# A change to a kernel

A Trainium2 kernel in Tile for eight cores. Each change is traced through the code before it is run; then its result is given, and at the end why.

## The inputs

From the reference program:

~~~python
kernel_name = 'mk_adaln_d1_jaxref_r4_b88a9c'
~~~

The reference program's inputs, by name, type and shape, before any split over the cores:

~~~text
L0_attn_x: bfloat16 [8, 512, 256]
L0_attn_in_proj_w: bfloat16 [1024, 256]
L0_attn_conv_w: bfloat16 [512, 4]
L0_attn_conv_b: bfloat16 [512]
L0_attn_x_proj_w: bfloat16 [48, 512]
L0_attn_dt_proj_w: bfloat16 [512, 16]
L0_attn_dt_proj_b: bfloat16 [512]
L0_attn_A_log: bfloat16 [512, 16]
L0_attn_D: bfloat16 [512]
L0_attn_out_proj_w: bfloat16 [256, 512]
L0_attn_ln1_w: bfloat16 [256]
L0_attn_ln1_b: bfloat16 [256]
L0_attn_ffn_w1: bfloat16 [512, 256]
L0_attn_ffn_b1: bfloat16 [512]
L0_attn_ffn_w2: bfloat16 [256, 512]
L0_attn_ffn_b2: bfloat16 [256]
L0_attn_ln2_w: bfloat16 [256]
L0_attn_ln2_b: bfloat16 [256]
L0_ffn_gate_w: bfloat16 [256, 8]
L0_ffn_gate_b: bfloat16 [8]
L0_ffn_w1: bfloat16 [8, 256, 1024]
L0_ffn_b1: bfloat16 [8, 1024]
L0_ffn_w2: bfloat16 [8, 1024, 256]
L0_ffn_b2: bfloat16 [8, 256]
L0_c: bfloat16 [8, 256]
L0_wmod: bfloat16 [256, 1536]
~~~

## The kernel

This version passes the check below. Parts that the changes do not touch are left out, as marked.

~~~python
from contextlib import ExitStack
import concourse.tile as tile
from concourse import bass, mybir
AF = mybir.ActivationFunctionType
ALU = mybir.AluOpType
F32 = mybir.dt.float32
BF = mybir.dt.bfloat16
I32 = mybir.dt.int32
ET = mybir.EngineType
P = 128
L = 512
DM = 256
DI = 512
DS = 16
NE = 8
FF = 1024
CH = [(0, 256), (256, 256)]
STEP = 512
HC = 256
def input_shard_spec():
    ax = ("core_a", "core_b", "hbm")
    return {"L0_attn_x": (ax, None, None), "L0_c": (ax, None)}
def kernel(tc, ins, outs):
# ... lines 24 to 31 left out
    act, vec, pool, pe, sp = nc.scalar, nc.vector, nc.gpsimd, nc.tensor, nc.sync
    def rows(ap):
        return ap.rearrange("(r f) -> r f", f=P)
    with tc.sbuf_pool(name="const", bufs=1) as cp, \
         tc.tile_pool(name="dram", bufs=1, space=bass.MemoryType.DRAM) as dp, \
# ... lines 37 to 43 left out
        def pre(shape=(P, 512), dt=F32):
            return ppps.tile(list(shape), dt, name="pre", tag="pre")
        x_sb = [cp.tile([P, 2, DM], BF, name=f"x_sb{i}") for i in range(2)]
        cT = pp.tile([P, 2], BF, name="cT")
        wmA = pp.tile([P, 2, 512], BF, name="wmA")
        inw = pp.tile([P, 4, DM], BF, name="inw")
        inz = pp.tile([P, 4, DM], BF, name="inz")
        convw = pp.tile([P, 16], BF, name="convw")
        vecA = pp.tile([8, P], BF, name="vecA")
        vecB = pp.tile([12, P], BF, name="vecB")
        xpw = pp.tile([48, DI], BF, name="xpw")
        dtw = pp.tile([P, 4, DS], BF, name="dtw")
        alog = pp.tile([P, 4, DS], BF, name="alog")
        gatew = cp.tile([P, 2, NE], BF, name="gatew")
        gateb = cp.tile([P, NE], BF, name="gateb")
        fb2 = cp.tile([P, DM], BF, name="fb2")
        fb2r = cp.tile([1, DM], BF, name="fb2r")
        b1s = cp.tile([P, FF], BF, name="b1s")
        b2s = cp.tile([P, DM], BF, name="b2s")
        w1 = cp.tile([P, NE, 2, FF], BF, name="w1")
        w2 = cp.tile([P, NE, 8, DM], BF, name="w2")
        ident = cp.tile([P, P], BF, name="ident")
        e0 = cp.tile([P, P], BF, name="e0")
        ones = cp.tile([P, P], BF, name="ones")
        upper = cp.tile([P, P], BF, name="upper")
        iota1 = cp.tile([P, P], BF, name="iota1")
        sel = cp.tile([P, NE, P], BF, name="sel")
        maskT = cp.tile([P, P], BF, name="maskT")
        heT = [cp.tile([P, 8, P], BF, name=f"heT{i}") for i in range(2)]
        hg = [cp.tile([P, 2, P], BF, name=f"hg{i}") for i in range(2)]
        dA = [cp.tile([P, STEP], F32, name=f"dA{i}") for i in range(6)]
        nhalf = pp.tile([P, 2], F32, name="nhalf")
        st0 = pp.tile([P, 4, 6], F32, name="st0")
        mv0 = pp.tile([P, 4, 2], F32, name="mv0")
        rs0 = pp.tile([P, 2, 2], F32, name="rs0")
        xh = pp.tile([P, 4, DM], BF, name="xh")
        vTA = cp.tile([P, 8], F32, name="vTA")
        vTB = cp.tile([P, 12], F32, name="vTB")
        b30 = cp.tile([P, 4], F32, name="b30")
        c30 = cp.tile([P, 1], F32, name="c30")
        ci = cp.tile([1, 4], I32, name="ci")
        yTs = [cp.tile([P, 2, P], BF, name=f"yTs{i}") for i in range(2)]
        eps = cp.tile([P, 2], F32, name="eps")
        b99 = cp.tile([P, 4], F32, name="b99")
        b1c = cp.tile([P, 4], BF, name="b1c")
        sc_bf = cp.tile([P, 2], BF, name="sc_bf")
        modA = pp.tile([P, 4], F32, name="modA")
        hT = [cp.tile([P, L], BF, name=f"hT{k}") for k in range(2)]
        dconv = pp.tile([P, 16, P], BF, name="dconv")
        WxT = pp.tile([P, 2, DI], BF, name="WxT")
        WzT = pp.tile([P, 2, DI], BF, name="WzT")
        xpT = pp.tile([P, 4, 48], BF, name="xpT")
        dtT = cp.tile([DS, DI], BF, name="dtT")
        xr = [pp.tile([P, L + 4], BF, name=f"xr{b}") for b in range(4)]
        xsT = [cp.tile([P, 4, HC], BF, name=f"xsT{c}") for c in range(2)]
        xdT = [cp.tile([48, HC], BF, name=f"xdT{c}") for c in range(2)]
        ygT = [cp.tile([P, L], BF, name=f"ygT{b}") for b in range(4)]
        cdram = dp.tile([DS, L], BF, name="cdram")
        CB = cp.tile([P, 2, DS, HC], BF, name="CB", tag="CB")
        Btok = [cp.tile([P, 2, DS], F32, name=f"Btok{c}") for c in range(2)]
        diagB = [[cp.tile([P, 8, P], BF, name=f"diagB{s}{h}") for h in range(2)] for s in range(4)]
        A = cp.tile([P, 4, DS], F32, name="A")
        dt = [[cp.tile([P, HC], F32, name=f"dt{c}{b}") for b in range(4)] for c in range(2)]
        uT = [[cp.tile([P, 2, P], BF, name=f"uT{c}{b}") for b in range(4)] for c in range(2)]
        diagD = cp.tile([P, 4, P], BF, name="diagD")
        outT = cp.tile([P, 4, DM], BF, name="outT")
        w1T = cp.tile([P, 2, DI], BF, name="w1T")
        w2T = cp.tile([P, 4, DM], BF, name="w2T")
        RT = cp.tile([P, 2, DM], BF, name="RT")
        G = cp.tile([P, DM], F32, name="G")
        gbr = cp.tile([P, DM], F32, name="gbr")
        cb1 = cp.tile([P, DM], F32, name="cb1")
        sbr = cp.tile([P, DM], F32, name="sbr")
        xB = cp.tile([P, 4, DM], F32, name="xB")
        hl = [cp.tile([P, DS], F32, name=f"hl{b}") for b in range(4)]
        outst = cp.tile([P, 4, DM], BF, name="outst")
        VB = {"D": 0, "ln1_w": 4, "ln1_b": 6, "ffn_b1": 8}
        def vcol(nm, i):
            if nm in VB:
                return vTB[:, VB[nm] + i:VB[nm] + i + 1]
            j = {"conv_b": 0, "dt_proj_b": 4}[nm] + i
            return vTA[:, j:j + 1]
        def cs(c):
            return slice(c * HC, (c + 1) * HC)
# ... lines 128 to 148 left out
        for b in range(4):
            pool.memset(xr[b][:, 0:3], 0.0)
        for tl in (gateb, fb2, b1s, b2s, e0, sel, maskT):
            vec.memset(tl[:], 0.0)
        for i in range(6):
            vec.memset(dA[i][:].rearrange("p (a t) -> p a t", t=P)[:, :, 0:1], 0.0)
# ... lines 155 to 161 left out
        def warmup(n):
            for _ in range(n):
                pe.matmul(out=warm[:], lhsT=ident[:], rhs=ident[:].unsqueeze(1).to_broadcast([P, 4, P]),
                          start=True, stop=True)
# ... lines 166 to 191 left out
        def trw(dst, src_, k, eng):
            pw = pre((P, DI), BF)
            for b in range(4):
                pe.transpose(out=pw[:, b * P:(b + 1) * P], in_=src_[:, b, k * P:(k + 1) * P], identity=ident[:])
            (eng.copy if eng is act else eng.tensor_copy)(out=dst[:, k, :], in_=pw[:])
        trw(WxT, inw, 0, act)
        trw(WxT, inw, 1, act)
        def mk_hT(c):
            pt = [pre((P, HC), BF) for _ in range(2)]
            for s in range(2):
                for k in range(2):
                    pe.transpose(out=pt[k][:, s * P:(s + 1) * P], in_=xh[:, 2 * c + s, k * P:(k + 1) * P], identity=ident[:])
            vec.tensor_scalar(out=hT[0][:, cs(c)], in0=pt[0][:], scalar1=modA[:, 0:1], scalar2=modA[:, 2:3],
                              op0=ALU.mult, op1=ALU.add)
            act.activation(out=hT[1][:, cs(c)], in_=pt[1][:], func=AF.Identity, scale=modA[:, 1:2], bias=modA[:, 3:4])
        def in_x(c):
            for b in range(4):
                px = pre((P, HC))
                for k in range(2):
                    pe.matmul(out=px[:], lhsT=WxT[:, k, b * P:(b + 1) * P], rhs=hT[k][:, cs(c)],
                              start=(k == 0), stop=(k == 1))
                if b % 2:
                    act.copy(out=xr[b][:, 3 + c * HC:3 + (c + 1) * HC], in_=px[:])
                else:
                    vec.tensor_copy(out=xr[b][:, 3 + c * HC:3 + (c + 1) * HC], in_=px[:])
        def conv(c):
            for b in range(4):
                px = pre((P, HC))
                for t in range(4):
                    pe.matmul(out=px[:], lhsT=dconv[:, 4 * b + t, :], rhs=xr[b][:, c * HC + t:(c + 1) * HC + t],
                              start=(t == 0), stop=(t == 3))
                act.activation(out=xsT[c][:, b, :], in_=px[:], func=AF.Silu, bias=vcol("conv_b", b))
# ... lines 224 to 238 left out
        def mk_diagB(s, h):
            pool.affine_select(out=diagB[s][h][:],
                               in_=Btok[s // 2][:, s % 2, 8 * h:8 * h + 8].unsqueeze(2).to_broadcast([P, 8, P]),
                               compare_op=ALU.is_equal, fill=0.0, base=0, pattern=[[0, 8], [-1, P]],
                               channel_multiplier=1)
# ... lines 244 to 249 left out
        vec.tensor_copy(out=vTA[:], in_=pvA[:])
# ... lines 251 to 255 left out
        vec.tensor_copy(out=xpT[:], in_=pxp[:])
# ... lines 257 to 269 left out
        vec.tensor_scalar(out=b30[:], in0=vTA[:, 4:8], scalar1=-1.0, scalar2=30.0, op0=ALU.mult, op1=ALU.add)
# ... lines 271 to 273 left out
        vec.tensor_copy(out=dtT[:], in_=pdt[:])
        act.activation(out=A[:], in_=alog[:], func=AF.Exp)
        vec.tensor_scalar(out=A[:], in0=A[:], scalar1=-1.0, scalar2=None, op0=ALU.mult)
        def dt_path(alloc, wk, c, b, fast=False):
            pd = alloc((P, HC))
            pe.matmul(out=pd[:], lhsT=dtT[:, b * P:(b + 1) * P], rhs=xdT[c][0:DS, :], start=True, stop=True)
            m = wk.tile([P, HC], F32, name="spm", bufs=1)
            act.activation(out=m[:], in_=pd[:], func=AF.Relu, scale=-1.0, bias=b30[:, b:b + 1])
            act.activation(out=m[:], in_=m[:], func=AF.Exp, scale=-1.0, bias=c30[:, 0:1])
            act.activation(out=m[:], in_=m[:], func=AF.Ln, bias=1.0)
            yield
            vec.scalar_tensor_tensor(out=dt[c][b][:], in0=pd[:], scalar=vcol("dt_proj_b", b), in1=m[:],
                                     op0=ALU.add, op1=ALU.max)
            yield
            u = wk.tile([P, HC], BF, name="u", bufs=1)
            (vec if fast else pool).tensor_tensor(out=u[:], in0=dt[c][b][:], in1=xsT[c][:, b, :], op=ALU.mult)
            yield
            pu = alloc((P, HC), BF)
            for s in range(2):
                pe.transpose(out=pu[:, s * P:(s + 1) * P], in_=u[:, s * P:(s + 1) * P], identity=ident[:])
            act.copy(out=uT[c][b][:], in_=pu[:].rearrange("p (s d) -> p s d", s=2))
            yield
        for _ in dt_path(pre, pp, 0, 0, fast=True):
# ... lines 297 to 301 left out
        vec.tensor_copy(out=vTB[:], in_=pvB[:])
# ... lines 303 to 306 left out
        prep.__exit__(None, None, None)
        pbig = stack.enter_context(tc.psum_pool(name="big", bufs=3, reuse_waits="tile"))
        py = stack.enter_context(tc.psum_pool(name="py", bufs=1, reuse_waits="tile"))
        pps = stack.enter_context(tc.psum_pool(name="ps", bufs=3, reuse_waits="tile"))
        sc = stack.enter_context(tc.sbuf_pool(name="scan", bufs=4, reuse_waits="tile"))
        tail = [0]
        def ps(shape=(P, 512), dt=F32):
            if tail[0]:
                tail[0] += 1
                if tail[0] % 2:
                    return pbig.tile(list(shape), dt, name="big", tag="big")
            return pps.tile(list(shape), dt, name="ps", tag="ps")
        latep = tc.sbuf_pool(name="late", bufs=1, reuse_waits="tile")
        lp = latep.__enter__()
        outw = lp.tile([P, 2, DI], BF, name="outw")
        fw1 = lp.tile([P, 4, DM], BF, name="fw1")
        fw2 = lp.tile([P, 2, DI], BF, name="fw2")
        wmG = lp.tile([P, 2, 4, DM], BF, name="wmG")
        ln2bc = lp.tile([P, 2, DM], BF, name="ln2bc")
        gab = lp.tile([P, 2, DM], F32, name="gab")
        sg = lp.tile([P, 2, DM], F32, name="sg")
# ... lines 328 to 398 left out
        steps = []
        for c, (t0, T) in enumerate(CH):
            ng = STEP // T
            for b in range(4):
                for q in range(DS // ng):
                    steps.append((c, b, q))
        N = len(steps)
        hs, hcs, pbs, yps, cgs = {}, {}, {}, {}, {}
        def dAv(i):
            T = CH[steps[i][0]][1]
            return dA[i % 6][:].rearrange("p (a t) -> p a t", t=T)
        def exps(i):
            if i >= N:
                return
            c, b, q = steps[i]
            t0, T = CH[c]
            ng = STEP // T
            lo = t0 % HC
            v = dAv(i)
            for j in range(ng):
                n = ng * q + j
                act.activation(out=v[:, j, 1:T], in_=dt[t0 // HC][b][:, lo + 1:lo + T], func=AF.Exp, scale=A[:, b, n:n + 1])
        def dbx(i):
            if i >= N:
                return
            c, b, q = steps[i]
            t0, T = CH[c]
            ng = STEP // T
            sb = T // P
            if c and b == 0 and q == 0:
                d0 = sc.tile([P, 4, DS], F32, name="d0", bufs=1)
                for bb in range(4):
                    pool.tensor_tensor(out=d0[:, bb, :], in0=A[:, bb, :],
                                       in1=dt[t0 // HC][bb][:, t0 % HC:t0 % HC + 1].to_broadcast([P, DS]), op=ALU.mult)
                act.activation(out=d0[:], in_=d0[:], func=AF.Exp)
                cgs[c] = d0
            if c and q == 0:
                cg = sc.tile([P, DS], BF, name="cg", bufs=2)
                pool.tensor_tensor(out=cg[:], in0=cgs[c][:, b, :], in1=hl[b][:], op=ALU.mult)
                cgs[c, b] = cg
            pb_ = pbig.tile([P, ng, T], F32, name="big", tag="big")
            n0 = ng * q
            for s2 in range(sb):
                s = t0 // P + s2
                pe.matmul(out=pb_[:, :, s2 * P:(s2 + 1) * P], lhsT=uT[s // 2][b][:, s % 2, :],
                          rhs=diagB[s][n0 // 8][:, n0 % 8:n0 % 8 + ng, :],
                          start=(s2 == 0), stop=(s2 == sb - 1 and not c))
            if c:
                pe.matmul(out=pb_[:, :, 0], lhsT=ident[:], rhs=cgs[c, b][:, n0:n0 + ng], start=False, stop=True)
            pbs[i] = pb_
        def scan(i):
            c, b, q = steps[i]
            T = CH[c][1]
            h = sc.tile([P, STEP // T, T], BF, name="h")
            vec.tensor_tensor_scan(out=h[:].rearrange("p a t -> p (a t)"), data0=dA[i % 6][:],
                                   data1=pbs.pop(i)[:].rearrange("p a t -> p (a t)"),
                                   initial=0.0, op0=ALU.mult, op1=ALU.add)
            hs[i] = h
        def hmul(i):
            if i < 0 or i >= N:
                return
            c, b, q = steps[i]
            t0, T = CH[c]
            ng = STEP // T
            h = hs.pop(i)
            if c + 1 < len(CH):
                act.copy(out=hl[b][:, ng * q:ng * q + ng], in_=h[:, :, T - 1])
            hc = sc.tile([P, ng, T], BF, name="hc")
            (vec if i % 6 == 5 else pool).tensor_tensor(out=hc[:], in0=h[:], in1=CB[:, t0 // HC, ng * q:ng * q + ng, t0 % HC:t0 % HC + T], op=ALU.mult)
            hcs[i] = hc
        def ysum(i):
            if i < 0 or i >= N:
                return
            c, b, q = steps[i]
            t0, T = CH[c]
            ng = STEP // T
            if q == 0:
                yps[b] = py.tile([P, T], F32, name="yp")
                pe.matmul(out=yps[b][:], lhsT=diagD[:, b, :], rhs=xsT[t0 // HC][:, b, t0 % HC:t0 % HC + T], start=True, stop=False)
            hc = hcs.pop(i)
            last = q == DS // ng - 1
            for j in range(ng):
                pe.matmul(out=yps[b][:], lhsT=ident[:], rhs=hc[:, j, :], start=False, stop=(last and j == ng - 1))
            return last
        def yg(i):
            c, b, q = steps[i]
            t0, T = CH[c]
            vec.tensor_tensor(out=ygT[b][:, t0:t0 + T], in0=yps[b][:], in1=ygT[b][:, t0:t0 + T], op=ALU.mult)
        def rstd(mv, k, sb):
            r_ = wp.tile([P, 2], F32, name="rstd")
            act.activation(out=r_[:, 0:sb], in_=mv[:, 0:sb, 1], func=AF.Ln, bias=eps[:, k:k + 1])
            act.activation(out=r_[:, 0:sb], in_=r_[:, 0:sb], func=AF.Exp, scale=-0.5)
            return r_
        def stats(src_, sb):
            st = wp.tile([P, 2, 6], F32, name="st")
            mv = wp.tile([P, 2, 2], F32, name="mv")
            for s2 in range(sb):
                vec.bn_stats(out=st[:, s2, :], in_=src_[:, s2, :])
            for s2 in range(sb):
                vec.bn_aggr(out=mv[:, s2, :], in_=st[:, s2, :])
            return mv
        units = {}
        def post(c):
# ... lines 502 to 504 left out
            for s2 in range(sb):
# ... lines 506 to 509 left out
                for b in range(4):
                    pe.matmul(out=pa[:, s2, :], lhsT=ygT[b][:, ts:ts + P], rhs=outT[:, b, :], start=False, stop=(b == 3))
            mv = stats(pa, sb)
            yield
            r_ = rstd(mv, 0, sb)
            xh1 = wp.tile([P, sb, DM], BF, name="xh1")
            for s2 in range(sb):
                vec.tensor_scalar(out=xh1[:, s2, :], in0=pa[:, s2, :], scalar1=mv[:, s2, 0:1], scalar2=r_[:, s2:s2 + 1],
                                  op0=ALU.subtract, op1=ALU.mult)
            yield
            h1T = wp.tile([P, 2, T], BF, name="h1T")
            pt = ps((P, 2, T), BF)
            for k in range(2):
                for s2 in range(sb):
                    pe.transpose(out=pt[:, k, s2 * P:(s2 + 1) * P], in_=xh1[:, s2, k * P:(k + 1) * P], identity=ident[:])
            for k in range(2):
                act.activation(out=h1T[:, k, :], in_=pt[:, k, :], func=AF.Identity, scale=vcol("ln1_w", k),
                               bias=vcol("ln1_b", k))
            yield
            fT = wp.tile([P, 4, T], BF, name="fT")
            for f2 in range(2):
                pf = ps((P, 2, T))
                for f in range(2):
                    fb = 2 * f2 + f
                    for k in range(2):
                        pe.matmul(out=pf[:, f, :], lhsT=w1T[:, k, fb * P:(fb + 1) * P], rhs=h1T[:, k, :],
                                  start=(k == 0), stop=(k == 1))
                for f in range(2):
                    fb = 2 * f2 + f
                    act.activation(out=fT[:, fb, :], in_=pf[:, f, :], func=AF.Relu, scale=0.99, bias=b99[:, fb:fb + 1])
                yield
            pf2 = ps((P, sb, DM))
            for s2 in range(sb):
                sl = slice(s2 * P, (s2 + 1) * P)
                pe.matmul(out=pf2[:, s2, :], lhsT=e0[:], rhs=fb2[:], start=True, stop=False)
                for k in range(2):
                    pe.matmul(out=pf2[:, s2, k * P:(k + 1) * P], lhsT=h1T[:, k, sl], rhs=ident[:], start=False, stop=False)
                    pe.matmul(out=pf2[:, s2, :], lhsT=h1T[:, k, sl], rhs=RT[:, k, :], start=False, stop=False)
                for fb in range(4):
                    pe.matmul(out=pf2[:, s2, :], lhsT=fT[:, fb, sl], rhs=w2T[:, fb, :], start=False, stop=(fb == 3))
            mv = stats(pf2, sb)
            x1 = wp.tile([P, sb, DM], F32, name="x1")
            for s2 in range(sb):
                vec.scalar_tensor_tensor(out=x1[:, s2, :], in0=pf2[:, s2, :], scalar=mv[:, s2, 0:1], in1=G[:],
                                         op0=ALU.subtract, op1=ALU.mult)
            yield
            r_ = rstd(mv, 0, sb)
            for s2 in range(sb):
                vec.scalar_tensor_tensor(out=x1[:, s2, :], in0=x1[:, s2, :], scalar=r_[:, s2:s2 + 1],
                                         in1=xB[:, t0 // P + s2, :], op0=ALU.mult, op1=ALU.add)
            mv = stats(x1, sb)
            h3f = wp.tile([P, sb, DM], F32, name="h3f")
            for s2 in range(sb):
                vec.scalar_tensor_tensor(out=h3f[:, s2, :], in0=x1[:, s2, :], scalar=mv[:, s2, 0:1], in1=cb1[:],
                                         op0=ALU.subtract, op1=ALU.mult)
            yield
            r_ = rstd(mv, 1, sb)
            h3 = wp.tile([P, sb, DM], BF, name="h3")
            for s2 in range(sb):
                vec.scalar_tensor_tensor(out=h3[:, s2, :], in0=h3f[:, s2, :], scalar=r_[:, s2:s2 + 1], in1=sbr[:],
                                         op0=ALU.mult, op1=ALU.add)
            units[c] = (x1, h3)
            yield
        def moe(c, s2, un):
            t0, T = CH[c]
            x1, h3 = units[c]
            h3T = wp.tile([P, 2, P], BF, name="h3T")
            pt = ps((P, 2, P), BF)
            for k in range(2):
                pe.transpose(out=pt[:, k, :], in_=h3[:, s2, k * P:(k + 1) * P], identity=ident[:])
# ... lines 580 to 582 left out
            for k in range(2):
                pe.matmul(out=pl[:], lhsT=h3T[:, k, :], rhs=gatew[:, k, :], start=(k == 0), stop=False)
            pe.matmul(out=pl[:], lhsT=e0[:], rhs=gateb[:], start=False, stop=True)
            m8 = wp.tile([P, 8], F32, name="m8")
            vec.max(out=m8[:], in_=pl[:])
            mask = wp.tile([P, NE], BF, name="mask")
            vec.tensor_scalar(out=mask[:], in0=pl[:], scalar1=m8[:, 1:2], scalar2=None, op0=ALU.is_ge)
            yield
            pc = ps((P, 2, NE))
            pe.matmul(out=pc[:, 0, :], lhsT=upper[:], rhs=mask[:], start=True, stop=True)
            pe.matmul(out=pc[:, 1, :], lhsT=ones[:], rhs=mask[:], start=True, stop=True)
            pmt = ps((NE, P), BF)
            pe.transpose(out=pmt[:], in_=mask[:], identity=ident[:])
            cnt = wp.tile([1, NE], I32, name="cnt")
            vec.tensor_scalar(out=cnt[:], in0=pc[0:1, 1, :], scalar1=1.0, scalar2=None, op0=ALU.max)
            posm = wp.tile([P, NE], BF, name="posm")
            vec.tensor_tensor(out=posm[:], in0=pc[:, 0, :], in1=mask[:], op=ALU.mult)
            S = wp.tile([P, NE, P], BF, name="S")
            vec.tensor_tensor(out=S[:], in0=iota1[:].unsqueeze(1).to_broadcast([P, NE, P]),
                              in1=posm[:].unsqueeze(2).to_broadcast([P, NE, P]), op=ALU.is_equal)
            vec.tensor_copy(out=maskT[0:NE, :], in_=pmt[:])
            yield
            c1_, c128, c4, c2_ = cregs
            _, ne = nc.values_load_multi_w_load_instructions(
# ... lines 607 to 609 left out
            for e in (0, 4):
                pe.move_shape([pe.shape_register(e + i) for i in range(4)],
                              [((c1_, ne[e + i]), unit, unit, unit) for i in range(4)])
                act.move_shape([act.shape_register(e + i) for i in range(4)],
                               [((c1_, ne[e + i]), (c128, c4), unit, unit) for i in range(4)])
                act.move_shape([act.shape_register(8 + e + i) for i in range(4)],
                               [((c1_, ne[e + i]), (c128, c2_), unit, unit) for i in range(4)])
            ST = wp.tile([P, NE, P], BF, name="ST")
            pst = ps((P, NE, P), BF)
            for e in range(NE):
                pe.transpose(out=pst[:, e, :], in_=S[:, e, :], identity=ident[:])
            act.copy(out=ST[:], in_=pst[:])
            yield
            acc = py.tile([P, DM], F32, name="acc")
            pe.matmul(out=acc[:], lhsT=maskT[:], rhs=b2s[:], start=True, stop=False)
            yts = {}
            for e in range(NE + 4):
                if e < NE:
                    pr, ar2 = pe.shape_register(e), act.shape_register(8 + e)
                    pg = ps((P, 2, P))
                    for k in range(2):
                        pe.matmul(out=pg[:, k, :].shape_from_register(pr), lhsT=h3[:, s2, k * P:(k + 1) * P],
                                  rhs=S[:, e, :].shape_from_register(pr), start=True, stop=True)
                    act.activation(out=hg[e % 2][:].shape_from_register(ar2), in_=pg[:].shape_from_register(ar2), func=AF.Copy)
                if 0 <= e - 1 < NE:
                    e1 = e - 1
                    pr, ar = pe.shape_register(e1), act.shape_register(e1)
                    for f2 in range(2):
                        pf = ps((P, 4, P))
                        for f in range(4):
# ... lines 640 to 642 left out
                            for k in range(2):
                                pe.matmul(out=pf[:, f, :].shape_from_register(pr), lhsT=w1[:, e1, k, fb * P:(fb + 1) * P],
                                          rhs=hg[e1 % 2][:, k, :].shape_from_register(pr), start=False, stop=(k == 1))
                        act.activation(out=heT[e1 % 2][:, 4 * f2:4 * f2 + 4, :].shape_from_register(ar),
                                       in_=pf[:].shape_from_register(ar), func=AF.Relu)
                if 0 <= e - 2 < NE:
                    e2 = e - 2
                    pr, ar2 = pe.shape_register(e2), act.shape_register(8 + e2)
                    po = ps((P, 2, P))
                    for dh in range(2):
                        for fb in range(8):
                            pe.matmul(out=po[:, dh, :].shape_from_register(pr), lhsT=w2[:, e2, fb, dh * P:(dh + 1) * P],
                                      rhs=heT[e2 % 2][:, fb, :].shape_from_register(pr), start=(fb == 0), stop=(fb == 7))
                    act.activation(out=yTs[e2 % 2][:].shape_from_register(ar2), in_=po[:].shape_from_register(ar2), func=AF.Copy)
                if 0 <= e - 3 < NE:
                    e3 = e - 3
                    pk = ps((P, 2, P), BF)
                    for dh in range(2):
                        pe.transpose(out=pk[:, dh, :], in_=yTs[e3 % 2][:, dh, :], identity=ident[:])
                    yt = wp.tile([P, DM], BF, name="yt", bufs=2)
                    vec.tensor_copy(out=yt[:], in_=pk[:].rearrange("p a b -> p (a b)"))
                    yts[e3] = yt
                if e >= 4:
                    pe.matmul(out=acc[:], lhsT=ST[:, e - 4, :], rhs=yts.pop(e - 4)[:], start=False, stop=(e == NE + 3))
                yield
            fo = wp.tile([P, DM], F32, name="fo")
            vec.tensor_tensor(out=fo[:], in0=acc[:], in1=gbr[:], op=ALU.mult)
            vec.tensor_tensor(out=outst[:, t0 // P + s2, :], in0=fo[:], in1=x1[:, s2, :], op=ALU.add)
            yield
        wp = None
        cregs = None
        def load_cregs():
            _, v = nc.values_load_multi_w_load_instructions(
                ci[0:1, :], engines=[ET.PE, ET.Activation], min_val=1, max_val=P,
                skip_runtime_bounds_check_because="constants 1, 128, 4 and 2 written by this kernel")
            return v
        def bg0():
            for b in range(1, 4):
                yield from dt_path(ps, sc, 0, b)
            for b in range(4):
                yield from dt_path(ps, sc, 1, b)
        def bg1():
            for _ in range(12):
                yield
            for s in range(2, 4):
                for h in range(2):
                    mk_diagB(s, h)
                    yield
            yield from late_prep()
        def bg_chunk(c):
            yield from post(c)
            for s2 in range(CH[c][1] // P):
                yield from moe(c, s2, 0)
        def weave(lo, hi, *bgs):
            for i in range(lo, hi):
                exps(i + 4)
                dbx(i + 2)
                hmul(i - 1)
                last = ysum(i - 2)
                scan(i)
                if last:
                    yg(i - 2)
                for bg in bgs:
                    next(bg, None)
        def drain():
            hmul(N - 1)
            if ysum(N - 2):
                yg(N - 2)
            if ysum(N - 1):
                yg(N - 1)
        n0 = sum(1 for s in steps if s[0] == 0)
        for i in range(4):
# ... lines 715 to 717 left out
        b0 = bg0()
        b1 = bg1()
        weave(0, n0 + 2, b0, b1)
        for _ in b1:
            pass
        latep.__exit__(None, None, None)
        wp = stack.enter_context(tc.sbuf_pool(name="work", bufs=1, reuse_waits="tile"))
        cregs = load_cregs()
        for t_ in heT + hg + yTs:
            vec.memset(t_[:], 0.0)
        b1 = bg_chunk(0)
        weave(n0 + 2, N, b1)
        drain()
        tail[0] = 1
        for _ in b1:
            pass
        for _ in bg_chunk(1):
            pass
        order.__exit__(None, None, None)
        every = cp.tile([P, 8, 4 * DM], BF, name="every", tag="CB")
        with tc.collective(replica_groups=[list(range(8))], shared_outs=[every[:]], sems=1) as cc:
# ... lines 739 to 745 left out
~~~

## The check

Each version is built for the chip and then run in the instruction-level simulator with its race detector on. The run must end, and the outputs must be finite and agree with the reference within bounds. A version can fail by a data race, a semaphore race, a deadlock, NaN or inf, wrong values, a read of memory that it has not written, or a refusal by the build. The simulator fills memory that was never written with NaN and refuses most reads of bytes that still belong to an earlier tile. Tile gives a tile its slot at its first write; tiles of one tag take their slots in the order in which the code first writes them, while other ready work may be reordered; a deadlock over slots is found when the kernel is built. The race detector takes semaphore waits and drains, with what follows from them, as order. Queue order serves between TensorE's matmuls and transposes, except in the row-tile case below; on another engine it does not order a compute instruction's write after an earlier compute instruction's read, whatever the distance. It also counts as data races, when nothing orders them, two engines on one PSUM bank and 32-partition quadrant, reads included; two matmuls from different row tiles of one tiling mode into one bank and quadrant; and two Pool instructions in which different Q7 cores both read or both write the same 16 partitions, the cores being counted from each operand's start partition. A wait on an engine's compute instruction covers its earlier compute instructions. Most reads of SBUF or PSUM bytes last written under another tensor's name are refused, padding included.

## Change 1, to the kernel above

~~~diff
--- before.py
+++ after.py
@@ -14,7 +14,7 @@
 DS = 16
 NE = 8
 FF = 1024
-CH = [(0, 256), (256, 256)]
+CH = [(0, 256), (256, 128), (384, 128)]
 STEP = 512
 HC = 256
 def input_shard_spec():
@@ -68,9 +68,9 @@
         upper = cp.tile([P, P], BF, name="upper")
         iota1 = cp.tile([P, P], BF, name="iota1")
         sel = cp.tile([P, NE, P], BF, name="sel")
-        maskT = cp.tile([P, P], BF, name="maskT")
-        heT = [cp.tile([P, 8, P], BF, name=f"heT{i}") for i in range(2)]
-        hg = [cp.tile([P, 2, P], BF, name=f"hg{i}") for i in range(2)]
+        maskT = [cp.tile([P, P], BF, name=f"maskT{i}") for i in range(2)]
+        heT = [cp.tile([P, 8, P], BF, name=f"heT{i}") for i in range(4)]
+        hg = [cp.tile([P, 2, P], BF, name=f"hg{i}") for i in range(4)]
         dA = [cp.tile([P, STEP], F32, name=f"dA{i}") for i in range(6)]
         nhalf = pp.tile([P, 2], F32, name="nhalf")
         st0 = pp.tile([P, 4, 6], F32, name="st0")
@@ -82,7 +82,8 @@
         b30 = cp.tile([P, 4], F32, name="b30")
         c30 = cp.tile([P, 1], F32, name="c30")
         ci = cp.tile([1, 4], I32, name="ci")
-        yTs = [cp.tile([P, 2, P], BF, name=f"yTs{i}") for i in range(2)]
+        yTs = [cp.tile([P, 2, P], BF, name=f"yTs{i}") for i in range(4)]
+        zer = cp.tile([P, P], BF, name="zer")
         eps = cp.tile([P, 2], F32, name="eps")
         b99 = cp.tile([P, 4], F32, name="b99")
         b1c = cp.tile([P, 4], BF, name="b1c")
@@ -148,7 +149,7 @@
         pool.memset(nhalf[:], -0.5)
         for b in range(4):
             pool.memset(xr[b][:, 0:3], 0.0)
-        for tl in (gateb, fb2, b1s, b2s, e0, sel, maskT):
+        for tl in (gateb, fb2, b1s, b2s, e0, sel, zer, maskT[0], maskT[1]):
             vec.memset(tl[:], 0.0)
         for i in range(6):
             vec.memset(dA[i][:].rearrange("p (a t) -> p a t", t=P)[:, :, 0:1], 0.0)
@@ -277,10 +278,11 @@
         def dt_path(alloc, wk, c, b, fast=False):
             pd = alloc((P, HC))
             pe.matmul(out=pd[:], lhsT=dtT[:, b * P:(b + 1) * P], rhs=xdT[c][0:DS, :], start=True, stop=True)
-            m = wk.tile([P, HC], F32, name="spm", bufs=1)
+            m = wk.tile([P, HC], F32, name="spm", bufs=2)
             act.activation(out=m[:], in_=pd[:], func=AF.Relu, scale=-1.0, bias=b30[:, b:b + 1])
             act.activation(out=m[:], in_=m[:], func=AF.Exp, scale=-1.0, bias=c30[:, 0:1])
             act.activation(out=m[:], in_=m[:], func=AF.Ln, bias=1.0)
+            yield
             yield
             vec.scalar_tensor_tensor(out=dt[c][b][:], in0=pd[:], scalar=vcol("dt_proj_b", b), in1=m[:],
                                      op0=ALU.add, op1=ALU.max)
@@ -308,7 +310,7 @@
         pbig = stack.enter_context(tc.psum_pool(name="big", bufs=3, reuse_waits="tile"))
         py = stack.enter_context(tc.psum_pool(name="py", bufs=1, reuse_waits="tile"))
         pps = stack.enter_context(tc.psum_pool(name="ps", bufs=3, reuse_waits="tile"))
-        sc = stack.enter_context(tc.sbuf_pool(name="scan", bufs=4, reuse_waits="tile"))
+        sc = stack.enter_context(tc.sbuf_pool(name="scan", bufs=5, reuse_waits="tile"))
         tail = [0]
         def ps(shape=(P, 512), dt=F32):
             if tail[0]:
@@ -403,6 +405,7 @@
                 for q in range(DS // ng):
                     steps.append((c, b, q))
         N = len(steps)
+        n0 = sum(1 for s in steps if s[0] == 0)
         hs, hcs, pbs, yps, cgs = {}, {}, {}, {}, {}
         def dAv(i):
             T = CH[steps[i][0]][1]
@@ -415,6 +418,8 @@
             ng = STEP // T
             lo = t0 % HC
             v = dAv(i)
+            if T == P and i < n0 + 6:
+                pool.memset(dA[i % 6][:].rearrange("p (a t) -> p a t", t=HC)[:, :, P:P + 1], 0.0)
             for j in range(ng):
                 n = ng * q + j
                 act.activation(out=v[:, j, 1:T], in_=dt[t0 // HC][b][:, lo + 1:lo + T], func=AF.Exp, scale=A[:, b, n:n + 1])
@@ -436,7 +441,7 @@
                 cg = sc.tile([P, DS], BF, name="cg", bufs=2)
                 pool.tensor_tensor(out=cg[:], in0=cgs[c][:, b, :], in1=hl[b][:], op=ALU.mult)
                 cgs[c, b] = cg
-            pb_ = pbig.tile([P, ng, T], F32, name="big", tag="big")
+            pb_ = pbig.tile([P, STEP], F32, name="big", tag="big")[:].rearrange("p (a t) -> p a t", t=T)
             n0 = ng * q
             for s2 in range(sb):
                 s = t0 // P + s2
@@ -449,9 +454,9 @@
         def scan(i):
             c, b, q = steps[i]
             T = CH[c][1]
-            h = sc.tile([P, STEP // T, T], BF, name="h")
-            vec.tensor_tensor_scan(out=h[:].rearrange("p a t -> p (a t)"), data0=dA[i % 6][:],
-                                   data1=pbs.pop(i)[:].rearrange("p a t -> p (a t)"),
+            h = sc.tile([P, STEP], BF, name="h")[:].rearrange("p (a t) -> p a t", t=T)
+            vec.tensor_tensor_scan(out=h.rearrange("p a t -> p (a t)"), data0=dA[i % 6][:],
+                                   data1=pbs.pop(i).rearrange("p a t -> p (a t)"),
                                    initial=0.0, op0=ALU.mult, op1=ALU.add)
             hs[i] = h
         def hmul(i):
@@ -463,8 +468,8 @@
             h = hs.pop(i)
             if c + 1 < len(CH):
                 act.copy(out=hl[b][:, ng * q:ng * q + ng], in_=h[:, :, T - 1])
-            hc = sc.tile([P, ng, T], BF, name="hc")
-            (vec if i % 6 == 5 else pool).tensor_tensor(out=hc[:], in0=h[:], in1=CB[:, t0 // HC, ng * q:ng * q + ng, t0 % HC:t0 % HC + T], op=ALU.mult)
+            hc = sc.tile([P, STEP], BF, name="hc")[:].rearrange("p (a t) -> p a t", t=T)
+            (vec if (i % 4 == 3 if c == 0 else i % 6 == 5) else pool).tensor_tensor(out=hc, in0=h, in1=CB[:, t0 // HC, ng * q:ng * q + ng, t0 % HC:t0 % HC + T], op=ALU.mult)
             hcs[i] = hc
         def ysum(i):
             if i < 0 or i >= N:
@@ -473,17 +478,17 @@
             t0, T = CH[c]
             ng = STEP // T
             if q == 0:
-                yps[b] = py.tile([P, T], F32, name="yp")
-                pe.matmul(out=yps[b][:], lhsT=diagD[:, b, :], rhs=xsT[t0 // HC][:, b, t0 % HC:t0 % HC + T], start=True, stop=False)
+                yps[b] = py.tile([P, HC], F32, name="yp")[:, 0:T]
+                pe.matmul(out=yps[b], lhsT=diagD[:, b, :], rhs=xsT[t0 // HC][:, b, t0 % HC:t0 % HC + T], start=True, stop=False)
             hc = hcs.pop(i)
             last = q == DS // ng - 1
             for j in range(ng):
-                pe.matmul(out=yps[b][:], lhsT=ident[:], rhs=hc[:, j, :], start=False, stop=(last and j == ng - 1))
+                pe.matmul(out=yps[b], lhsT=ident[:], rhs=hc[:, j, :], start=False, stop=(last and j == ng - 1))
             return last
         def yg(i):
             c, b, q = steps[i]
             t0, T = CH[c]
-            vec.tensor_tensor(out=ygT[b][:, t0:t0 + T], in0=yps[b][:], in1=ygT[b][:, t0:t0 + T], op=ALU.mult)
+            vec.tensor_tensor(out=ygT[b][:, t0:t0 + T], in0=yps[b], in1=ygT[b][:, t0:t0 + T], op=ALU.mult)
         def rstd(mv, k, sb):
             r_ = wp.tile([P, 2], F32, name="rstd")
             act.activation(out=r_[:, 0:sb], in_=mv[:, 0:sb, 1], func=AF.Ln, bias=eps[:, k:k + 1])
@@ -509,35 +514,37 @@
                               start=(k == 0), stop=False)
                 for b in range(4):
                     pe.matmul(out=pa[:, s2, :], lhsT=ygT[b][:, ts:ts + P], rhs=outT[:, b, :], start=False, stop=(b == 3))
+            yield
             mv = stats(pa, sb)
             yield
             r_ = rstd(mv, 0, sb)
-            xh1 = wp.tile([P, sb, DM], BF, name="xh1")
+            yield
+            xh1 = wp.tile([P, 2, DM], BF, name="xh1", tag="tmpB")
             for s2 in range(sb):
                 vec.tensor_scalar(out=xh1[:, s2, :], in0=pa[:, s2, :], scalar1=mv[:, s2, 0:1], scalar2=r_[:, s2:s2 + 1],
                                   op0=ALU.subtract, op1=ALU.mult)
             yield
-            h1T = wp.tile([P, 2, T], BF, name="h1T")
+            h1T = wp.tile([P, 2, HC], BF, name="h1T", tag="tmpB")
             pt = ps((P, 2, T), BF)
             for k in range(2):
                 for s2 in range(sb):
                     pe.transpose(out=pt[:, k, s2 * P:(s2 + 1) * P], in_=xh1[:, s2, k * P:(k + 1) * P], identity=ident[:])
             for k in range(2):
-                act.activation(out=h1T[:, k, :], in_=pt[:, k, :], func=AF.Identity, scale=vcol("ln1_w", k),
+                act.activation(out=h1T[:, k, 0:T], in_=pt[:, k, :], func=AF.Identity, scale=vcol("ln1_w", k),
                                bias=vcol("ln1_b", k))
             yield
-            fT = wp.tile([P, 4, T], BF, name="fT")
+            fT = wp.tile([P, 4, HC], BF, name="fT", tag="tmpA")
             for f2 in range(2):
                 pf = ps((P, 2, T))
                 for f in range(2):
                     fb = 2 * f2 + f
                     for k in range(2):
-                        pe.matmul(out=pf[:, f, :], lhsT=w1T[:, k, fb * P:(fb + 1) * P], rhs=h1T[:, k, :],
+                        pe.matmul(out=pf[:, f, :], lhsT=w1T[:, k, fb * P:(fb + 1) * P], rhs=h1T[:, k, 0:T],
                                   start=(k == 0), stop=(k == 1))
                 for f in range(2):
                     fb = 2 * f2 + f
-                    act.activation(out=fT[:, fb, :], in_=pf[:, f, :], func=AF.Relu, scale=0.99, bias=b99[:, fb:fb + 1])
-                yield
+                    act.activation(out=fT[:, fb, 0:T], in_=pf[:, f, :], func=AF.Relu, scale=0.99, bias=b99[:, fb:fb + 1])
+            yield
             pf2 = ps((P, sb, DM))
             for s2 in range(sb):
                 sl = slice(s2 * P, (s2 + 1) * P)
@@ -547,33 +554,34 @@
                     pe.matmul(out=pf2[:, s2, :], lhsT=h1T[:, k, sl], rhs=RT[:, k, :], start=False, stop=False)
                 for fb in range(4):
                     pe.matmul(out=pf2[:, s2, :], lhsT=fT[:, fb, sl], rhs=w2T[:, fb, :], start=False, stop=(fb == 3))
+            yield
             mv = stats(pf2, sb)
-            x1 = wp.tile([P, sb, DM], F32, name="x1")
+            x1 = wp.tile([P, 2, DM], F32, name="x1", bufs=2)
+            r_ = rstd(mv, 0, sb)
             for s2 in range(sb):
                 vec.scalar_tensor_tensor(out=x1[:, s2, :], in0=pf2[:, s2, :], scalar=mv[:, s2, 0:1], in1=G[:],
                                          op0=ALU.subtract, op1=ALU.mult)
             yield
-            r_ = rstd(mv, 0, sb)
             for s2 in range(sb):
                 vec.scalar_tensor_tensor(out=x1[:, s2, :], in0=x1[:, s2, :], scalar=r_[:, s2:s2 + 1],
                                          in1=xB[:, t0 // P + s2, :], op0=ALU.mult, op1=ALU.add)
             mv = stats(x1, sb)
-            h3f = wp.tile([P, sb, DM], F32, name="h3f")
+            r_ = rstd(mv, 1, sb)
+            h3f = wp.tile([P, 2, DM], F32, name="h3f", tag="tmpA")
             for s2 in range(sb):
                 vec.scalar_tensor_tensor(out=h3f[:, s2, :], in0=x1[:, s2, :], scalar=mv[:, s2, 0:1], in1=cb1[:],
                                          op0=ALU.subtract, op1=ALU.mult)
             yield
-            r_ = rstd(mv, 1, sb)
-            h3 = wp.tile([P, sb, DM], BF, name="h3")
+            h3 = wp.tile([P, 2, DM], BF, name="h3", bufs=2)
             for s2 in range(sb):
                 vec.scalar_tensor_tensor(out=h3[:, s2, :], in0=h3f[:, s2, :], scalar=r_[:, s2:s2 + 1], in1=sbr[:],
                                          op0=ALU.mult, op1=ALU.add)
-            units[c] = (x1, h3)
+            units[c] = [x1, h3, None]
             yield
         def moe(c, s2, un):
             t0, T = CH[c]
-            x1, h3 = units[c]
-            h3T = wp.tile([P, 2, P], BF, name="h3T")
+            x1, h3, _ = units[c]
+            h3T = wp.tile([P, 2, P], BF, name=f"h3T{un}")
             pt = ps((P, 2, P), BF)
             for k in range(2):
                 pe.transpose(out=pt[:, k, :], in_=h3[:, s2, k * P:(k + 1) * P], identity=ident[:])
@@ -583,9 +591,10 @@
             for k in range(2):
                 pe.matmul(out=pl[:], lhsT=h3T[:, k, :], rhs=gatew[:, k, :], start=(k == 0), stop=False)
             pe.matmul(out=pl[:], lhsT=e0[:], rhs=gateb[:], start=False, stop=True)
-            m8 = wp.tile([P, 8], F32, name="m8")
+            yield
+            m8 = wp.tile([P, 8], F32, name=f"m8{un}")
             vec.max(out=m8[:], in_=pl[:])
-            mask = wp.tile([P, NE], BF, name="mask")
+            mask = wp.tile([P, NE], BF, name=f"mask{un}")
             vec.tensor_scalar(out=mask[:], in0=pl[:], scalar1=m8[:, 1:2], scalar2=None, op0=ALU.is_ge)
             yield
             pc = ps((P, 2, NE))
@@ -593,14 +602,15 @@
             pe.matmul(out=pc[:, 1, :], lhsT=ones[:], rhs=mask[:], start=True, stop=True)
             pmt = ps((NE, P), BF)
             pe.transpose(out=pmt[:], in_=mask[:], identity=ident[:])
-            cnt = wp.tile([1, NE], I32, name="cnt")
+            yield
+            cnt = wp.tile([1, NE], I32, name=f"cnt{un}")
             vec.tensor_scalar(out=cnt[:], in0=pc[0:1, 1, :], scalar1=1.0, scalar2=None, op0=ALU.max)
-            posm = wp.tile([P, NE], BF, name="posm")
+            posm = wp.tile([P, NE], BF, name=f"posm{un}")
             vec.tensor_tensor(out=posm[:], in0=pc[:, 0, :], in1=mask[:], op=ALU.mult)
-            S = wp.tile([P, NE, P], BF, name="S")
+            S = wp.tile([P, NE, P], BF, name=f"S{un}")
             vec.tensor_tensor(out=S[:], in0=iota1[:].unsqueeze(1).to_broadcast([P, NE, P]),
                               in1=posm[:].unsqueeze(2).to_broadcast([P, NE, P]), op=ALU.is_equal)
-            vec.tensor_copy(out=maskT[0:NE, :], in_=pmt[:])
+            vec.tensor_copy(out=maskT[un][0:NE, :], in_=pmt[:])
             yield
             c1_, c128, c4, c2_ = cregs
             _, ne = nc.values_load_multi_w_load_instructions(
@@ -608,32 +618,37 @@
                 skip_runtime_bounds_check_because="counts of 128 tokens, clamped from below to 1")
             unit = (c1_, c1_)
             for e in (0, 4):
-                pe.move_shape([pe.shape_register(e + i) for i in range(4)],
+                pe.move_shape([pe.shape_register(8 * un + e + i) for i in range(4)],
                               [((c1_, ne[e + i]), unit, unit, unit) for i in range(4)])
-                act.move_shape([act.shape_register(e + i) for i in range(4)],
+                act.move_shape([act.shape_register(8 * un + e + i) for i in range(4)],
                                [((c1_, ne[e + i]), (c128, c4), unit, unit) for i in range(4)])
-                act.move_shape([act.shape_register(8 + e + i) for i in range(4)],
+                act.move_shape([act.shape_register(16 + 8 * un + e + i) for i in range(4)],
                                [((c1_, ne[e + i]), (c128, c2_), unit, unit) for i in range(4)])
-            ST = wp.tile([P, NE, P], BF, name="ST")
+            ST = wp.tile([P, NE, P], BF, name=f"ST{un}")
             pst = ps((P, NE, P), BF)
             for e in range(NE):
                 pe.transpose(out=pst[:, e, :], in_=S[:, e, :], identity=ident[:])
             act.copy(out=ST[:], in_=pst[:])
             yield
-            acc = py.tile([P, DM], F32, name="acc")
-            pe.matmul(out=acc[:], lhsT=maskT[:], rhs=b2s[:], start=True, stop=False)
-            yts = {}
-            for e in range(NE + 4):
+            if units[c][2] is None:
+                at = py.tile([P, 2, DM], F32, name="acc")
+                sb = T // P
+                pe.matmul(out=at[:, 0:sb, :].rearrange("p a d -> p (a d)"), lhsT=zer[:], rhs=b1s[:, 0:sb * DM], start=True, stop=False)
+                units[c][2] = at
+            acc = units[c][2][:, s2, :]
+            pe.matmul(out=acc, lhsT=maskT[un][:], rhs=b2s[:], start=False, stop=False)
+            yts, pks = {}, {}
+            for e in range(NE + 5):
                 if e < NE:
-                    pr, ar2 = pe.shape_register(e), act.shape_register(8 + e)
+                    pr, ar2 = pe.shape_register(8 * un + e), act.shape_register(16 + 8 * un + e)
                     pg = ps((P, 2, P))
                     for k in range(2):
                         pe.matmul(out=pg[:, k, :].shape_from_register(pr), lhsT=h3[:, s2, k * P:(k + 1) * P],
                                   rhs=S[:, e, :].shape_from_register(pr), start=True, stop=True)
-                    act.activation(out=hg[e % 2][:].shape_from_register(ar2), in_=pg[:].shape_from_register(ar2), func=AF.Copy)
+                    act.activation(out=hg[2 * un + e % 2][:].shape_from_register(ar2), in_=pg[:].shape_from_register(ar2), func=AF.Copy)
                 if 0 <= e - 1 < NE:
                     e1 = e - 1
-                    pr, ar = pe.shape_register(e1), act.shape_register(e1)
+                    pr, ar = pe.shape_register(8 * un + e1), act.shape_register(8 * un + e1)
                     for f2 in range(2):
                         pf = ps((P, 4, P))
                         for f in range(4):
@@ -642,31 +657,33 @@
                                       rhs=sel[:, e1, :].shape_from_register(pr), start=True, stop=False)
                             for k in range(2):
                                 pe.matmul(out=pf[:, f, :].shape_from_register(pr), lhsT=w1[:, e1, k, fb * P:(fb + 1) * P],
-                                          rhs=hg[e1 % 2][:, k, :].shape_from_register(pr), start=False, stop=(k == 1))
-                        act.activation(out=heT[e1 % 2][:, 4 * f2:4 * f2 + 4, :].shape_from_register(ar),
+                                          rhs=hg[2 * un + e1 % 2][:, k, :].shape_from_register(pr), start=False, stop=(k == 1))
+                        act.activation(out=heT[2 * un + e1 % 2][:, 4 * f2:4 * f2 + 4, :].shape_from_register(ar),
                                        in_=pf[:].shape_from_register(ar), func=AF.Relu)
                 if 0 <= e - 2 < NE:
                     e2 = e - 2
-                    pr, ar2 = pe.shape_register(e2), act.shape_register(8 + e2)
+                    pr, ar2 = pe.shape_register(8 * un + e2), act.shape_register(16 + 8 * un + e2)
                     po = ps((P, 2, P))
                     for dh in range(2):
                         for fb in range(8):
                             pe.matmul(out=po[:, dh, :].shape_from_register(pr), lhsT=w2[:, e2, fb, dh * P:(dh + 1) * P],
-                                      rhs=heT[e2 % 2][:, fb, :].shape_from_register(pr), start=(fb == 0), stop=(fb == 7))
-                    act.activation(out=yTs[e2 % 2][:].shape_from_register(ar2), in_=po[:].shape_from_register(ar2), func=AF.Copy)
+                                      rhs=heT[2 * un + e2 % 2][:, fb, :].shape_from_register(pr), start=(fb == 0), stop=(fb == 7))
+                    act.activation(out=yTs[2 * un + e2 % 2][:].shape_from_register(ar2), in_=po[:].shape_from_register(ar2), func=AF.Copy)
                 if 0 <= e - 3 < NE:
                     e3 = e - 3
                     pk = ps((P, 2, P), BF)
                     for dh in range(2):
-                        pe.transpose(out=pk[:, dh, :], in_=yTs[e3 % 2][:, dh, :], identity=ident[:])
-                    yt = wp.tile([P, DM], BF, name="yt", bufs=2)
-                    vec.tensor_copy(out=yt[:], in_=pk[:].rearrange("p a b -> p (a b)"))
-                    yts[e3] = yt
-                if e >= 4:
-                    pe.matmul(out=acc[:], lhsT=ST[:, e - 4, :], rhs=yts.pop(e - 4)[:], start=False, stop=(e == NE + 3))
+                        pe.transpose(out=pk[:, dh, :], in_=yTs[2 * un + e3 % 2][:, dh, :], identity=ident[:])
+                    pks[e3] = pk
+                if 0 <= e - 4 < NE:
+                    yt = wp.tile([P, DM], BF, name=f"yt{un}", bufs=2)
+                    vec.tensor_copy(out=yt[:], in_=pks.pop(e - 4)[:].rearrange("p a b -> p (a b)"))
+                    yts[e - 4] = yt
+                if e >= 5:
+                    pe.matmul(out=acc, lhsT=ST[:, e - 5, :], rhs=yts.pop(e - 5)[:], start=False, stop=(e == NE + 4))
                 yield
-            fo = wp.tile([P, DM], F32, name="fo")
-            vec.tensor_tensor(out=fo[:], in0=acc[:], in1=gbr[:], op=ALU.mult)
+            fo = wp.tile([P, DM], F32, name=f"fo{un}")
+            vec.tensor_tensor(out=fo[:], in0=acc, in1=gbr[:], op=ALU.mult)
             vec.tensor_tensor(out=outst[:, t0 // P + s2, :], in0=fo[:], in1=x1[:, s2, :], op=ALU.add)
             yield
         wp = None
@@ -689,35 +706,37 @@
                     mk_diagB(s, h)
                     yield
             yield from late_prep()
-        def bg_chunk(c):
+        def bg_post(c, after=None):
             yield from post(c)
-            for s2 in range(CH[c][1] // P):
-                yield from moe(c, s2, 0)
+        def bg_moe(c, s2, un):
+            while c not in units:
+                yield
+            yield from moe(c, s2, un)
         def weave(lo, hi, *bgs):
             for i in range(lo, hi):
                 exps(i + 4)
                 dbx(i + 2)
                 hmul(i - 1)
-                last = ysum(i - 2)
+                last = ysum(i - 3)
                 scan(i)
                 if last:
-                    yg(i - 2)
+                    yg(i - 3)
                 for bg in bgs:
                     next(bg, None)
         def drain():
             hmul(N - 1)
-            if ysum(N - 2):
-                yg(N - 2)
+            for i in (N - 3, N - 2):
+                if ysum(i):
+                    yg(i)
             if ysum(N - 1):
                 yg(N - 1)
-        n0 = sum(1 for s in steps if s[0] == 0)
         for i in range(4):
             exps(i)
         dbx(0)
         dbx(1)
         b0 = bg0()
         b1 = bg1()
-        weave(0, n0 + 2, b0, b1)
+        weave(0, n0 + 3, b0, b1)
         for _ in b1:
             pass
         latep.__exit__(None, None, None)
@@ -725,14 +744,19 @@
         cregs = load_cregs()
         for t_ in heT + hg + yTs:
             vec.memset(t_[:], 0.0)
-        b1 = bg_chunk(0)
-        weave(n0 + 2, N, b1)
+        strm = [bg_post(0), bg_moe(0, 0, 0), bg_moe(0, 1, 1)]
+        n1 = n0 + sum(1 for s in steps if s[0] == 1)
+        weave(n0 + 3, n1 + 3, *strm)
+        strm += [bg_post(1), bg_moe(1, 0, 0)]
+        weave(n1 + 3, N, *strm)
         drain()
         tail[0] = 1
-        for _ in b1:
-            pass
-        for _ in bg_chunk(1):
-            pass
+        strm += [bg_post(2), bg_moe(2, 0, 1)]
+        live = True
+        while live:
+            live = False
+            for s in strm:
+                live = next(s, 0) != 0 or live
         order.__exit__(None, None, None)
         every = cp.tile([P, 8, 4 * DM], BF, name="every", tag="CB")
         with tc.collective(replica_groups=[list(range(8))], shared_outs=[every[:]], sems=1) as cc:
~~~

### Trace

1. The diff, hunk by hunk.
 - `CH` becomes three chunks: T = 256, 128, 128.
 - `maskT` becomes two tiles; `heT`, `hg`, `yTs` become four each; `zer` [P, P] is new; the memset list covers `zer` and both `maskT`.
 - `dt_path`: `spm` bufs 1 to 2, and one extra `yield` after the Ln. Pool `scan` goes from bufs 4 to 5.
 - `n0` moves ahead of the helper functions; `exps` gains a Pool memset on dA columns.
 - `dbx`, `scan`, `hmul`, `ysum`, `yg`: fixed-size tiles (`big`, `h`, `hc`, `yp`) viewed by T; a new engine choice for `hc`.
 - `post`: yields moved, tags `tmpA`/`tmpB`, bufs=2 on `x1` and `h3`.
 - `moe`: names, shape registers and buffers by `un`; one `acc` bank per chunk, opened by a `zer` matmul; `yt` one trip later.
 - `weave`/`drain`: ysum lag 2 to 3; the first weave ends at n0 + 3; streams run round-robin.

2. Step numbers. For c=0, ng = 512/256 = 2, giving 8 steps per b and 32 in all: n0 = 32. For c=1 and c=2, ng = 4, giving 4 steps per b and 16 each: n1 = 48, N = 64. `dbx` assigns its own local `n0`; `exps` only reads the outer one, so no name clash arises.

3. Do the dA reset columns hold? The scan uses `initial=0.0` and needs a zero at each segment start. The first memset zeroes columns 0, 128, 256, 384. Chunk 0 writes `v[:, j, 1:T]`, which covers 128 and 384. The new memset views t=256 and takes column P of both halves, 128 and 384, for i = 32..37, hence all six `i % 6` buffers. Later steps write only 1:128 of each segment. Closed.

4. PSUM banks. `big` 3, `yp` 1 (1 KiB padded to a bank), `acc` 1 (2 × 256 × 4 = 2 KiB), `ps` 3: eight, which fits. In `dbx` with T=128 there is one start matmul over 4 × 128 = 512 columns, then `pb_[:, :, 0]` accumulates with start=False. The Trainium skill's PSUM page says a matmul without first_mm adds where the bit is set, and the first matmul set it on every column. Closed. For `acc`, the `zer` matmul starts both halves once, and every later matmul uses start=False, so neither half clears the other.

5. Does the `acc` slot (bufs=1) deadlock between chunks? By the printed yields, `post` publishes units on its tenth next. moe(1,0,0) begins on trip 10 of the 13 trips of weave(51, 64), so it has four nexts before the tail. Its `fo` is next 19, on tail trip 15. post(2) publishes on tail trip 10, and moe(2,0,1) opens `acc` on its sixth next, also tail trip 15, later in the `strm` list. So `fo` is emitted before the new first write. An unseen extra yield in `post`, or in `moe` before `acc` is opened, would shift both sides equally. Closed.

6. The ysum lag. Weave trip i does ysum(i-3); `hc` is written at hmul(i-1) and held about three of five slots. The first weave ends at i=34 with ysum(31) and yg(31), so post(0) has its `ygT`. `drain` takes 61, 62, 63 after hmul(63). Complete.

7. `hl` across chunks. For c=1, `cg` at b reads `hl[b]` in dbx(32+4b) at i = 30+4b. The overwrite by hmul(32+4b) comes at i = 33+4b, later. For c=2, b=0, dbx(48) at i=46 reads what hmul(32..35) wrote by i=36. Order holds.

8. The extra yield in `dt_path`: does every `dt` and `uT` still arrive before its reader? Yields per path are now two after the Ln, one after the `dt` write, one after `u`, one after the `uT` copy: five. `bg0` runs three paths for c=0 and four for c=1: seven paths, 35 nexts. weave(0, 35) gives exactly 35, one per trip, after that trip's `exps` and `dbx`. In path p (from 0), `dt` is written on next 5p+3, that is trip 5p+2, and `uT` on trip 5p+4.
 - (0,1), p=0: dt at trip 2, `exps(8)` at trip 4; uT at trip 4, `dbx(8)` at trip 6. Holds.
 - (1,0), p=3: dt at trip 17, `exps(32)` at trip 28. Holds.
 - (1,3), p=6: dt at trip 32, uT at trip 34; `exps(44)` at trip 40, `dbx(44)` at trip 42. Holds for these readers.

9. Is there an earlier reader of `dt[1][3]`? In `dbx`, `if c and b == 0 and q == 0:` builds `d0` for all four blocks: `for bb in range(4): pool.tensor_tensor(out=d0[:, bb, :], ..., in1=dt[t0 // HC][bb][:, t0 % HC:t0 % HC + 1]...)`. Its first trip is dbx(32), called as `dbx(i + 2)` on weave trip i=30, before that trip's `next(bg)`. By then `bg0` has had 30 nexts (trips 0..29).
 - dt[1][0], [1][1], [1][2] come at trips 17, 22, 27: written.
 - dt[1][3] comes on next 33, trip 32: not written. After 30 nexts the generator stands at the last yield of path (1,2), so even the `pd` matmul of (1,3) has not been emitted.

10. Does anything close that? With four yields per path as before, `dt` of (1,3) came on next 4·6+2 = 26, trip 25, ahead of trip 30. The added yield moves it seven trips later, and `dbx(i + 2)` did not move. Every printed write of `dt[1][3]` is the `scalar_tensor_tensor` in `dt_path(…, 1, 3)`, called only from `bg0`; the one earlier `dt_path` call is for (0, 0). Tile takes dependencies from code order, so the later write becomes a write after the read and cannot feed it. No wait can repair that. `late_prep` is partly left out, but its shown role gives no reason to write this tile.

11. The consequence. `dt[1][3]` is a bufs=1 tile of `cp` with no earlier first write, so the read of its column 0 touches bytes never written under that name. This does not depend on timing. The value would then go through `d0`'s Exp into cg(1,3) and the scans of steps 44..47, so NaN would follow if the read itself were let through.

12. Remaining places, briefly. The second `d0`, at dbx(48) on trip 46, reads column 128 of all four `dt[1]`, written by then. ACT shape registers now reach 31; the Trainium skill does not say how many exist. `maskT`, `S` and `ST` with `un=0` are rewritten by moe(1,0) after moe(0,0)'s last readers in code.

13. Weighing. The chunk views, the `acc` sharing and the lag change all close. The certain fault is the premature read of `dt[1][3]` by `d0` on trip 30, two trips before its only write. It is met on every schedule, while the register count is merely unknown. The forecast is a refused read of memory that was never written, with NaN as the less likely first label.

Verdict before the run: it reads memory that it has not written, or goes out of bounds (chance of passing: 5 in 100).

### Result

The version read memory that it had not written, or went out of bounds.

~~~text
concourse.bass_interp.WorkerFailure: Worker process crashed during simulation: 1 (exit code 1), 2 (exit code 1), 3 (exit code 1), 4 (exit code 1), 5 (exit code 1), 6 (exit code 1), 7 (exit code 1), 8 (exit code 1)
Worker 1 raised RuntimeError: Attempt to read data for sbuf tensor dt13_208 (id: 106) accessed memory that's uninitialized
(The other workers' errors are in this exception's `raised`, and on stderr.)
~~~

## Trying a fix

Steps 9 to 11 found this fault. The refused tensor dt13_208 is `dt[1][3]`, read by the four-block `d0` on trip 30 before its only write on trip 32. Building `d0` per block defers that read to trip 42 and keeps the added `yield`.

~~~diff
--- before.py
+++ after.py
@@ -431,14 +431,11 @@
             ng = STEP // T
             sb = T // P
-            if c and b == 0 and q == 0:
-                d0 = sc.tile([P, 4, DS], F32, name="d0", bufs=1)
-                for bb in range(4):
-                    pool.tensor_tensor(out=d0[:, bb, :], in0=A[:, bb, :],
-                                       in1=dt[t0 // HC][bb][:, t0 % HC:t0 % HC + 1].to_broadcast([P, DS]), op=ALU.mult)
+            if c and q == 0:
+                d0 = sc.tile([P, DS], F32, name="d0", bufs=2)
+                pool.tensor_tensor(out=d0[:], in0=A[:, b, :],
+                                   in1=dt[t0 // HC][b][:, t0 % HC:t0 % HC + 1].to_broadcast([P, DS]), op=ALU.mult)
                 act.activation(out=d0[:], in_=d0[:], func=AF.Exp)
-                cgs[c] = d0
-            if c and q == 0:
                 cg = sc.tile([P, DS], BF, name="cg", bufs=2)
-                pool.tensor_tensor(out=cg[:], in0=cgs[c][:, b, :], in1=hl[b][:], op=ALU.mult)
+                pool.tensor_tensor(out=cg[:], in0=d0[:], in1=hl[b][:], op=ALU.mult)
                 cgs[c, b] = cg
             pb_ = pbig.tile([P, STEP], F32, name="big", tag="big")[:].rearrange("p (a t) -> p a t", t=T)
~~~

In chunk 1 the blocks now read `dt[1][b]` on trips 30, 34, 38 and 42, after their writes on trips 17, 22, 27 and 32. Two [P, 16] fp32 slots take 128 bytes per partition against 256 before, and each is freed by its own `cg` product. The remaining risk is a fault in the rewritten streams, the shared `acc` bank or the left-out lines, which the early stop had hidden; the printed orders there close. Chance of passing: 77 in 100.

The patched version stopped with an error in the simulator.

~~~text
concourse.bass_interp.WorkerFailure: Worker process crashed during simulation: 1 (exit code 1), 2 (exit code 1), 3 (exit code 1), 4 (exit code 1), 5 (exit code 1), 6 (exit code 1), 7 (exit code 1), 8 (exit code 1)
Worker 1 raised RuntimeError: I-2925: start=False matmul into acc_1765 outside an open accumulation group in that PSUM bank (none started, already stopped, or the data belongs to another group): missing start=True?
(The other workers' errors are in this exception's `raised`, and on stderr.)
~~~

### A second try, on top of the first

The run shows that the first fault is gone: `dt13_208` is no longer refused, and another fault now shows. A matmul with start=False met `acc_1765` outside an open group. In chunk 0 both moe streams accumulate into one `acc` bank, opened once by the `zer` matmul. They publish together and run in step, so at e = 12 the s2 = 0 stream issues its last product with `stop=(e == NE + 4)`, and the s2 = 1 stream then issues its own start=False product into the closed bank. Sharing the bank set this off, with the stop left in each stream; step 4 weighed only the start. One repair is a single stop after both halves. A zero matmul over the whole opened range, issued by the last stream, overlaps both halves and so follows every product.

~~~diff
--- before.py
+++ after.py
@@ -678,5 +678,8 @@
                     yts[e - 4] = yt
                 if e >= 5:
-                    pe.matmul(out=acc, lhsT=ST[:, e - 5, :], rhs=yts.pop(e - 5)[:], start=False, stop=(e == NE + 4))
+                    pe.matmul(out=acc, lhsT=ST[:, e - 5, :], rhs=yts.pop(e - 5)[:], start=False, stop=False)
+                if e == NE + 4 and s2 == T // P - 1:
+                    pe.matmul(out=units[c][2][:, 0:T // P, :].rearrange("p a d -> p (a d)"), lhsT=zer[:],
+                              rhs=b1s[:, 0:(T // P) * DM], start=False, stop=True)
                 yield
             fo = wp.tile([P, DM], F32, name=f"fo{un}")
~~~

The bank stays open through both streams, and the closing product adds zero. In chunk 0 it is issued on weave trip 61, while both `fo` reads come on trip 62, so each depends on it. Chunks 1 and 2 have one half each and close themselves. No tile or slot is added. The risk left is a later fault in the tail, or a group rule of the simulator that the closing write meets differently. Chance of passing: 83 in 100.

The patched version passed the check.

The run confirms the order of `d0` and the single stop of `acc`; it was not run on a chip, and no run tested the second patch without the first. The first try's remark that the printed orders close was false for the stop of `acc`. The first fault is cured, and the second patch mends the bounds of the group, which the simulator checks. Given up is the four-block `d0`; half 0's `fo` now also waits for the zero product. That stop is last only while the `s2` = 1 stream of chunk 0 does not run ahead of the `s2` = 0 stream; the trip numbers assume no `yield` in the left-out lines.

## Why change 1 failed

The deciding rule for the first fault, that a read of unwritten bytes is refused, comes from the message; the order comes from the code. Before the change, four yields per path put the last `dt` write on trip 25, ahead of the one-time read on trip 30; that protected it. A chip would be harmed too (not run): the emitted program reads leftover SBUF bytes into `d0`, then `cg`, and a write traced later can only wait for that read.

The second fault has its own rule, from the second message: under the simulator's group rule, a start=False matmul such as these needs a group still open in its PSUM bank. Under that rule of the simulator, streams that share a group as here need one stop, after the last product of all of them. Before the change each `moe` call had its own `acc` tile, which it opened and stopped alone. The Trainium skill's PSUM page gives `last_mm` no observable effect on trn2, so the early stop is an error of the group's bounds that the simulator enforces; it would not by itself be expected to change a chip's sums.

The trace in hindsight. The forecast was right. Step 9 decided it, with step 8's recount. Step 4 is incomplete: it closes `acc` on its start alone and never asks which stream stops the group; step 13 repeats that the sharing closes, and the first try's run refuted it. One slip there: "starts both halves once" is true only in chunk 0, where sb = 2; chunks 1 and 2 write only the half that they use. Step 10's dismissal of `late_prep` rested on left-out lines; the message settles that the tile was still unwritten. Step 5's yield counts lean on partly unseen `post` and `moe`. Step 11's NaN continuation was not run, since the read was refused first. Step 12 leaves the shape-register count open; the patched version, which still uses ACT registers up to 31, passed.

To carry over. When a yield is added to a generator whose instances run serially beside a main loop, recount the trip on which each instance writes against every reader, especially a one-time reader that takes all blocks at once ahead of the per-block readers. When streams come to share one accumulation group, check its stop as well as its start.
